# A change to a kernel

A Trainium2 kernel in raw Bass. Each change is traced through the code before it is run; then its result is given, and at the end why.

## The inputs

From the reference program:

~~~python
kernel_name = 'mk_seq_preln_d1_jaxref_r8_e2c8a8'
~~~

The reference program's inputs, by name, type and shape:

~~~text
L0_attn_x: float32 [8, 256, 128]
L0_attn_Wqkv: float32 [3072, 128]
L0_attn_bqkv: float32 [3072]
L0_attn_Wout: float32 [128, 1024]
L0_attn_bout: float32 [128]
L0_attn_rel_k_emb: float32 [129, 64]
L0_attn_rel_v_emb: float32 [129, 64]
L0_attn_alphas_raw: float32 [3, 16]
L0_ffn_base_w: float32 [128, 128]
L0_ffn_base_b: float32 [128]
L0_ffn_lora_A: float32 [128, 8]
L0_ffn_lora_B: float32 [8, 8, 128]
L0_ffn_router_w: float32 [8, 128]
L0_ffn_router_b: float32 [8]
~~~

## The kernel

This version passes the check below. Parts that the changes do not touch are left out, as marked.

~~~python
import numpy as np
import concourse.bass as bass
from concourse import mybir
from contextlib import ExitStack
def preln_attention_ffn(nc: bass.Bass, x_d, wqkv_d, bv_d, wout_d, bout_d, relk_d, relv_d, alphas_d,
                        wffn_d, bffn_d, lorab_d, out_d):
    f32, bf16 = mybir.dt.float32, mybir.dt.bfloat16
    ALU, ACT = mybir.AluOpType, mybir.ActivationFunctionType
    AX = mybir.AxisListType
    B, N, DIM = x_d.shape
    P = 128
    DH = relv_d.shape[1]
    VOCAB = relv_d.shape[0]
    MAXREL = (VOCAB - 1) // 2
    NP = wqkv_d.shape[0]
    H = 2 * NP
    ORDER = alphas_d.shape[1] // H
    TOPK = 32
    ROUNDS = TOPK // 8
    SCALE = DH ** -0.5
    E_ = 8
    R_ = lorab_d.shape[0] // E_
    SCALING = 16 / R_
    EPS = 1e-5
    T = N // P
    TILES = B * T
    HEADS = B * H
    BODY = 4
    ITS = HEADS // BODY
    LOW = -3.0e38
    WIN = 192
    EXT = 2 * P + MAXREL - 1
    EDGE0, EDGE1 = MAXREL - 1, P - 1
    FFN = DIM + E_ + R_
    LATE = P + 2 * ORDER
    xT_d = nc.dram_tensor("xT_scratch", (P, B * N), f32).ap()
    cols_d = nc.dram_tensor("cols_scratch", (P, NP * 4), f32).ap()
    late_d = nc.dram_tensor("late_scratch", (NP, LATE), f32).ap()
    band_d = [nc.dram_tensor(f"band_scratch{i}", (P, T * EXT), f32).ap() for i in range(BODY)]
    diag_d = [nc.dram_tensor(f"diag_scratch{i}", (P, T * 2 * P), f32).ap() for i in range(BODY)]
    ctx = ExitStack()
    with ctx:
        def sb(name, shape, dt=f32):
            return ctx.enter_context(nc.sbuf_tensor(name, shape, dt))
        def sem(name):
            return ctx.enter_context(nc.semaphore(name))
        ident = sb("ident", [P, P])
        ones = sb("ones", [P, P])
        tri0 = sb("tri0", [DH, DH])
        tri1 = sb("tri1", [P, P])
        relk = sb("relk", [P, VOCAB])
# ... lines 52 to 71 left out
        late = [sb(f"late{i}", [P, LATE]) for i in range(2)]
        q_sb = [sb(f"q_sb{i}", [P, N]) for i in range(2)]
        k_sb = [sb(f"k_sb{i}", [P, N + 2 * MAXREL]) for i in range(2)]
        v_sb = [sb(f"v_sb{i}", [P, T, P]) for i in range(2)]
        band = [sb(f"band{i}", [P, T * EXT]) for i in range(BODY)]
        skew = [sb(f"skew{i}", [P, T, WIN]) for i in range(BODY)]
# ... lines 78 to 83 left out
        a_sb = [sb(f"a_sb{i}", [P, T, N]) for i in range(BODY)]
        aT = [sb(f"aT{i}", [P, T, N]) for i in range(2)]
        diag = [sb(f"diag{i}", [P, T, P]) for i in range(BODY)]
        diagT = [sb(f"diagT{i}", [P, N]) for i in range(2)]
        tail0 = [sb(f"tail0_{i}", [DH, P]) for i in range(2)]
        tail1 = [sb(f"tail1_{i}", [P, P]) for i in range(2)]
        tailx = sb("tailx", [DH, DH])
        v1 = [sb(f"v1_{i}", [P, T, DH]) for i in range(2)]
        v2 = [sb(f"v2_{i}", [P, T, DH]) for i in range(2)]
        u1 = [sb(f"u1_{i}", [P, T, DH]) for i in range(2)]
        u2 = [sb(f"u2_{i}", [P, T, DH]) for i in range(2)]
        u3 = [sb(f"u3_{i}", [P, T, DH]) for i in range(2)]
# ... lines 96 to 116 left out
        def pb(name):
            return ctx.enter_context(nc.psum_tensor(name, [P, 512], f32))
        ps_s = [pb("ps_s0"), pb("ps_s1")]
        ps_t = [pb("ps_t0"), pb("ps_t1")]
        ps_qk, ps_p, ps_gv, ps_r = pb("ps_qk"), pb("ps_p"), pb("ps_gv"), pb("ps_r")
        ps_g, ps_v = ps_gv[:, 0:N], ps_gv[:, N:2 * N]
# ... lines 123 to 138 left out
        qk_ready, qk_saved = sem("qk_ready"), sem("qk_saved")
        v_ready, v_saved, v_biased = sem("v_ready"), sem("v_saved"), sem("v_biased")
        p_ready, band_saved, edges = sem("p_ready"), sem("band_saved"), sem("edges")
        band_out = [sem(f"band_out{i}") for i in range(BODY)]
        skew_in = [sem(f"skew_in{i}") for i in range(BODY)]
        s_ready = sem("s_ready")
# ... lines 145 to 147 left out
        normed = sem("normed")
        diag_out = [sem(f"diag_out{i}") for i in range(BODY)]
        diag_in = [sem(f"diag_in{i}") for i in range(BODY)]
        t_ready, t_saved = sem("t_ready"), sem("t_saved")
        g_ready, g_saved = sem("g_ready"), sem("g_saved")
        tails = sem("tails")
        r1_ready, r2_ready, r3_ready = sem("r1_ready"), sem("r2_ready"), sem("r3_ready")
        r1_saved, r2_saved, r3_saved = sem("r1_saved"), sem("r2_saved"), sem("r3_saved")
        u_done = sem("u_done")
# ... lines 157 to 171 left out
        def sweep(eng, slot):
            for it in (-1, 0, 1):
                for s in range(BODY):
                    slot(it, s)
            with eng.Fori(2, ITS - 2) as it:
                for s in range(BODY):
                    slot(it, s)
            for it in (ITS - 2, ITS - 1, ITS):
                for s in range(BODY):
                    slot(it, s)
        def there(it, s):
            return not isinstance(it, int) or 0 <= BODY * it + s < HEADS
        def wait(eng, semaphore, each, it, s):
            if not isinstance(it, int) or BODY * it + s >= 0:
                eng.wait_ge(semaphore, it * (BODY * each) + (s + 1) * each)
        def wait_pair(eng, semaphore, each, it, s):
            if not isinstance(it, int) or BODY * it + s >= 0:
                eng.wait_ge(semaphore, it * (2 * each) + (s // 2 + 1) * each)
        def wait_dma(eng, ring, it, s):
            if not isinstance(it, int) or BODY * it + s >= 0:
                eng.wait_ge(ring[s % BODY], it * 16 + (s // BODY + 1) * 16)
        def wait_pair_dma(eng, ring, each, it, s):
            if not isinstance(it, int) or BODY * it + s >= 0:
                p = s // 2
                eng.wait_ge(ring[p % 2], it * each + (p // 2 + 1) * each)
        def batches(eng, body):
            body(0)
            with eng.Fori(1, B) as b:
                body(b)
        def reach(eng, semaphore, value):
            if not isinstance(value, int) or value > 0:
                eng.wait_ge(semaphore, value)
        def settle(eng):
            eng.sem_inc(passed)
        CONSTS = 13
        @block.sync
        def _(sp):
            sp.dma_start(x_sb[:], x_d.rearrange("b (t p) d -> p (b t) d", p=P)).then_inc(x_in, 16)
            for dst, src in ((relk[0:DH, :], relk_d), (relk[DH:P, :], relk_d), (relv[:], relv_d[0:P, :]),
# ... lines 211 to 216 left out
                             (bffn[:], bffn_d.to_broadcast([P, DIM + E_])), (lorab[:], lorab_d)):
                sp.dma_start(dst, src).then_inc(consts_in, 16)
            sp.wait_ge(made, 6)
            for i in range(BODY):
                sp.dma_start(diag_d[i], zeros[:]).then_inc(scratch_zero, 16)
            sp.wait_ge(tables, 1)
            sp.dma_start(cols_d, colt[:].rearrange("p h c -> p (h c)")).then_inc(tables_out, 16)
# ... lines 224 to 229 left out
            def load_pair(it, s):
                par = (s // 2) % 2
                pair = it * 2 + s // 2
                hp, b = pair % NP, pair // NP
                wait_pair(sp, v_ready, 1, it, s - 4)
                settle(sp)
                wait_pair(sp, qk_saved, 4, it, s - 4)
                settle(sp)
                sp.dma_start(w_sb[par][:], wqkv_d[bass.ds(hp, 1), :, 0:3 * P].rearrange("h p c -> p (h c)")
                             ).then_inc(pair_in[par], 16)
                sp.dma_start(cols[par][:], cols_d[:, bass.ds(hp * 4, 4)]).then_inc(pair_in[par], 16)
                sp.dma_start(xT[par][:], xT_d[:, bass.ds(b * N, N)]).then_inc(pair_in[par], 16)
            def load_late(it, s):
                par = (s // 2) % 2
                hp = (it * 2 + s // 2) % NP
                wait_pair(sp, v_biased, 1, it, s - 4)
                settle(sp)
                wait(sp, u_done, 2, it, s - 3)
                settle(sp)
                sp.dma_start(late[par][:], late_d[bass.ds(hp, 1), :].to_broadcast([P, LATE])
                             ).then_inc(late_in[par], 16)
            load_pair(0, 0)
            def slot(it, s):
                if there(it, s - 1):
                    r = (s - 1) % BODY
                    wait(sp, normed, T, it, s - 1)
                    settle(sp)
                    wait_dma(sp, diag_in, it, s - 1 - BODY)
                    src = a_sb[r][:].rearrange("p t n -> p (t n)")
                    src = bass.AP(src.tensor, 0, [[T * N, P], [N + MAXREL, T], [1, WIN]])
                    dst = bass.AP(diag_d[r].tensor, MAXREL, [[T * 2 * P, P], [WIN, T], [1, WIN]])
                    sp.dma_start(dst, src).then_inc(diag_out[r], 16)
                if there(it, s + 2):
                    r = (s + 2) % BODY
                    wait_dma(sp, band_out, it, s + 2)
                    settle(sp)
                    wait(sp, s_ready, 1, it, s + 2 - BODY)
                    src = bass.AP(band_d[r].tensor, P - 1, [[T * EXT - 1, P], [EXT, T], [1, WIN]])
                    sp.dma_start(skew[r][:], src).then_inc(skew_in[r], 16)
                if there(it, s - 1):
                    r = (s - 1) % BODY
                    wait_dma(sp, diag_out, it, s - 1)
                    settle(sp)
                    wait(sp, g_ready, 1, it, s - 1 - BODY)
                    src = bass.AP(diag_d[r].tensor, 0, [[T * 2 * P + 1, P], [2 * P, T], [1, P]])
                    sp.dma_start(diag[r][:], src).then_inc(diag_in[r], 16)
                if s % 2 == 0 and there(it, s):
                    load_late(it, s)
                if there(it, s + 3):
                    r = (s + 3) % BODY
                    wait(sp, edges, 4, it, s + 3)
                    settle(sp)
                    wait_dma(sp, skew_in, it, s + 3 - BODY)
                    sp.dma_start(band_d[r], band[r][:]).then_inc(band_out[r], 16)
                if s % 2 == 0 and there(it, s + 6):
                    load_pair(it, s + 6)
            sweep(sp, slot)
            def send(b):
                for t in range(T):
                    reach(sp, o_done, b * T + (t + 1))
                    settle(sp)
                    sp.dma_start(out_d[bass.ds(b, 1), t * P:(t + 1) * P, :].rearrange("b p d -> p (b d)"),
                                 o_sb[t][:]).then_inc(out_sent[t], 16)
# ... lines 293 to 296 left out
        def _(pool):
            nc.gpsimd.memset(ones[:], 1.0).then_inc(made, 1)
            pool.wait_ge(made, 1)
            nc.gpsimd.affine_select(out=ident[:], in_=ones[:], compare_op=ALU.is_equal, fill=0.0, base=0,
                                    pattern=[[-1, P]], channel_multiplier=1).then_inc(made, 1)
# ... lines 302 to 305 left out
            for i in range(2):
                last = nc.gpsimd.memset(tail0[i][:], 0.0)
            last.then_inc(made, 1)
            nc.gpsimd.memset(zeros[:], 0.0).then_inc(made, 1)
            pool.wait_ge(x_in, 16)
            pool.wait_ge(consts_in, 16 * CONSTS)
            pool.wait_ge(made, 6)
            def slot(it, s):
                if there(it, s - 1):
                    r, par = (s - 1) % BODY, (s - 1) % 2
                    wait(pool, rinv_done, 1, it, s - 1)
                    settle(pool)
                    for t in range(T):
                        nc.gpsimd.tensor_scalar(a_sb[r][:, t, :], a_sb[r][:, t, :], rinv[par][:, t:t + 1], 1.0,
                                                ALU.mult, ALU.mult).then_inc(normed, 1)
                if there(it, s - 2):
                    par = s % 2
                    wait(pool, t_saved, 1, it, s - 2)
                    wait(pool, r1_ready, 1, it, s - 4)
                    wait(pool, tails, 4, it, s - 3)
                    nc.gpsimd.tensor_tensor(tail0[par][:, DH:P], aT[par][0:DH, 0, DH:P], tri0[:],
                                            ALU.mult).then_inc(tails, 1)
                    nc.gpsimd.tensor_tensor(tail1[par][:], aT[par][:, 0, P:2 * P], tri1[:],
                                            ALU.mult).then_inc(tails, 1)
                    nc.gpsimd.tensor_tensor(tailx[:], aT[par][0:DH, 1, P + DH:2 * P], tri0[:],
                                            ALU.mult).then_inc(tails, 1)
                    pool.wait_ge(tails, it * (4 * BODY) + (4 * (s - 2) + 3))
                    nc.gpsimd.tensor_tensor(tail1[par][0:DH, DH:P], tail1[par][0:DH, DH:P], tailx[:],
                                            ALU.add).then_inc(tails, 1)
                if there(it, s - 3):
                    par = (s - 3) % 2
                    wait(pool, u_done, 2, it, s - 3)
                    wait(pool, summed, 2, it, s - 4)
                    nc.gpsimd.tensor_tensor(u12[:], u1[par][:], u2[par][:], ALU.add).then_inc(summed, 1)
                    pool.wait_ge(summed, it * (2 * BODY) + (2 * (s - 3) + 1))
                    settle(pool)
                    nc.gpsimd.tensor_tensor(res[:, bass.ds(it * BODY + (s - 3), 1), :, :].rearrange("p k t d -> p (k t d)"),
                                            u12[:].rearrange("p t d -> p (t d)"),
                                            u3[par][:].rearrange("p t d -> p (t d)"), ALU.add).then_inc(summed, 1)
                if s % 2 == 1 and there(it, s - 1):
                    par = ((s - 1) // 2) % 2
                    wait_pair(pool, v_saved, 1, it, s - 1)
                    wait_pair_dma(pool, late_in, 16, it, s - 1)
                    nc.gpsimd.tensor_tensor(v_sb[par][:], v_sb[par][:],
                                            late[par][:, 0:P].unsqueeze(1).to_broadcast([P, T, P]),
                                            ALU.add).then_inc(v_biased, 1)
                if there(it, s + 3):
                    r = (s + 3) % BODY
                    wait(pool, band_saved, 1, it, s + 3)
                    settle(pool)
                    for t, left in ((0, EDGE0), (1, EDGE1)):
                        o, right = t * EXT, EXT - VOCAB - left
                        for a, n, c in ((o, left, o + left), (o + left + VOCAB, right, o + left + VOCAB - 1)):
                            nc.gpsimd.tensor_scalar(band[r][:, a:a + n], ones[:, 0:n], band[r][:, c:c + 1], 1.0,
                                                    ALU.mult, ALU.mult).then_inc(edges, 1)
            sweep(pool, slot)
            pool.wait_ge(xn_done, TILES)
            nc.gpsimd.tensor_tensor(x_sb[:], x_sb[:], bout[:].unsqueeze(1).to_broadcast([P, TILES, DIM]),
                                    ALU.add).then_inc(xb_done, 1)
            pool.wait_ge(summed, 2 * HEADS)
            def gather(b):
                for t in range(T):
                    reach(pool, rT_ready, (b - 1) * (2 * T) + (2 * t + 2))
                    nc.gpsimd.tensor_copy(rcur[t][:], res[:, bass.ds(b * H, H), t, :]).then_inc(rcur_done, 1)
            batches(pool, gather)
        @block.scalar
        def _(act):
            act.wait_ge(consts_in, 16 * CONSTS)
            nc.scalar.activation(late_sb[:, :, P:LATE], al_sb[:].rearrange("p (h c) -> p h c", h=NP), ACT.Exp,
                                 scale=-1.0).then_inc(alpha_exp, 1)
            act.wait_ge(dve_p, 2 * TILES + 1)
            nc.scalar.activation(std[:], mv[:, :, 1], ACT.Sqrt).then_inc(std_done, 1)
            for g in range(TILES // 4):
                act.wait_ge(xnT_ready, g + 1)
                nc.scalar.copy(xnT[:, g * 4 * P:(g + 1) * 4 * P], ps_s[g % 2][:]).then_inc(xnT_saved, 1)
            def slot(it, s):
                if there(it, s - 2):
                    par = s % 2
                    wait(act, g_ready, 1, it, s - 2)
                    wait(act, r1_ready, 1, it, s - 4)
                    nc.scalar.copy(diagT[par][:], ps_g).then_inc(g_saved, 1)
                if there(it, s):
                    par = s % 2
                    wait(act, nmax_done, 1, it, s)
                    wait(act, masked, T, it, s - 2)
                    for t in range(T):
                        nc.scalar.activation(e_sb[par][:, t, :], ps_s[par][:, t * N:(t + 1) * N], ACT.Exp,
                                             bias=nmax[par][:, t:t + 1], scale=1.0).then_inc(exp_done, 1)
                if there(it, s - 1):
                    par = (s - 1) % 2
                    wait(act, t_ready, 1, it, s - 1)
                    wait(act, r3_ready, 1, it, s - 3)
                    wait(act, tails, 4, it, s - 3)
                    nc.scalar.copy(aT[par][:].rearrange("p c n -> p (c n)"), ps_t[par][:]).then_inc(t_saved, 1)
                if there(it, s + 3):
                    r = (s + 3) % BODY
                    wait(act, p_ready, 1, it, s + 3)
                    wait_dma(act, band_out, it, s + 3 - BODY)
                    dst = bass.AP(band[r][:].tensor, EDGE0, [[T * EXT, P], [EXT + EDGE1 - EDGE0, T], [1, VOCAB]])
                    nc.scalar.copy(dst, ps_p[:, 0:T * VOCAB].rearrange("p (t c) -> p t c", t=T)).then_inc(band_saved, 1)
                def alpha(j):
                    c = P + (s % 2) * ORDER + j
                    return late[((s - 2) // 2) % 2][:, c:c + 1]
                flat = "p t d -> p (t d)"
                if there(it, s - 2):
                    par = s % 2
                    wait(act, r1_ready, 1, it, s - 2)
                    wait(act, summed, 2, it, s - 4)
                    if s % 2 == 0:
                        wait_pair_dma(act, late_in, 16, it, s - 2)
                    nc.scalar.copy(v1[par][:].rearrange(flat), ps_r[:, 0:P]).then_inc(r1_saved, 1)
                if s % 2 == 0 and there(it, s + 4):
                    par = (s // 2) % 2
                    wait_pair(act, qk_ready, 1, it, s + 4)
                    wait(act, s_ready, 1, it, s + 1)
                    c = cols[par]
                    nc.scalar.activation(q_sb[par][:], ps_qk[:, 0:N], ACT.Identity, bias=c[:, 0:1],
                                         scale=1.0).then_inc(qk_saved, 1)
                    for a, n, src, col in ((0, MAXREL, 0, 2), (MAXREL, N, 0, 1), (MAXREL + N, MAXREL, N - MAXREL, 3)):
                        nc.scalar.activation(k_sb[par][:, a:a + n], ps_qk[:, N + src:N + src + n], ACT.Identity,
                                             bias=c[:, col:col + 1], scale=SCALE).then_inc(qk_saved, 1)
                if there(it, s - 2):
                    par = s % 2
                    wait(act, r2_ready, 1, it, s - 2)
                    nc.scalar.copy(v2[par][:].rearrange(flat), ps_r[:, P:2 * P]).then_inc(r2_saved, 1)
                    wait(act, r1_saved, 1, it, s - 2)
                    nc.scalar.activation(u1[par][:].rearrange(flat), v1[par][:].rearrange(flat), ACT.Copy,
                                         scale=alpha(0)).then_inc(u_done, 1)
                if s % 2 == 1 and there(it, s + 1):
                    par = ((s + 1) // 2) % 2
                    wait_pair(act, v_ready, 1, it, s + 1)
                    wait(act, r1_ready, 1, it, s - 2)
                    nc.scalar.copy(v_sb[par][:].rearrange("p t d -> p (t d)"), ps_v).then_inc(v_saved, 1)
                if there(it, s - 2):
                    par = s % 2
                    wait(act, r3_ready, 1, it, s - 2)
                    nc.scalar.activation(u3[par][:].rearrange(flat), ps_r[:, 2 * P:3 * P], ACT.Copy,
                                         scale=alpha(2)).then_inc(r3_saved, 1)
                    wait(act, r2_saved, 1, it, s - 2)
                    nc.scalar.activation(u2[par][:].rearrange(flat), v2[par][:].rearrange(flat), ACT.Copy,
                                         scale=alpha(1)).then_inc(u_done, 1)
            sweep(act, slot)
            def save_res(b):
                for t in range(T):
                    for half in range(2):
                        reach(act, y_ready, (b - 1) * T + (t + 1))
                        act.wait_ge(rT_ready, b * (2 * T) + (2 * t + half + 1))
                        nc.scalar.copy(rT[t][:, half * NP // 2:(half + 1) * NP // 2, :].rearrange("p h n -> p (h n)"),
                                       ps_s[half][:]).then_inc(rT_saved, 1)
# ... lines 455 to 457 left out
            def second(b):
                for t in range(T):
                    act.wait_ge(ynT_ready, b * T + (t + 1))
                    nc.scalar.copy(ynT[t][:], ps_t[t][:, 0:P]).then_inc(ynT_saved, 1)
                    act.wait_ge(lmax_done, b * T + (t + 1))
                    nc.scalar.activation(gate[t][:], base[t][:, DIM:DIM + E_], ACT.Exp, bias=lmax[t][:, 0:1],
                                         scale=1.0, accum_out=gsum[t][:, 0:1]).then_inc(gate_exp, 1)
                    act.wait_ge(zT_ready, b * T + (t + 1))
                    nc.scalar.mul(zT[t][:], ps_t[t][0:E_ * R_, P:2 * P], SCALING).then_inc(zT_saved, 1)
            batches(act, second)
        @block.vector
        def _(dve):
            steps = [0]
            def own(ins):
                steps[0] += 1
                ins.then_inc(dve_p, 1)
                dve.wait_ge(dve_p, steps[0])
# ... lines 475 to 493 left out
            for t in range(T):
                last = nc.vector.memset(z_sb[t][:], 0.0)
            last.then_inc(tables, 1)
            dve.wait_ge(std_done, 1)
            own(nc.vector.reciprocal(rstd[:], std[:]))
# ... lines 499 to 501 left out
            STEPS = T * (2 * ROUNDS - 1)
            def slot(it, s):
                if not there(it, s):
                    return
                par, r = s % 2, s % BODY
                m = top8[par]
                def own_step(i):
                    dve.wait_ge(top_step, i + 1)
                wait(dve, s_ready, 1, it, s)
                settle(dve)
                if there(it, s - 1):
                    dve.wait_ge(top_step, STEPS)
                    dve.sem_clear(top_step)
                step = 0
                for n in range(ROUNDS):
                    for t in range(T):
                        src = ps_s[par][:, t * N:(t + 1) * N] if n == 0 else work[t][:, (n - 1) % 2, :]
                        if n:
                            own_step(step - T)
                        nc.vector.max(m[:, t, 8 * n:8 * n + 8], src).then_inc(top_step, 1)
                        step += 1
                    if n < ROUNDS - 1:
                        for t in range(T):
                            src = ps_s[par][:, t * N:(t + 1) * N] if n == 0 else work[t][:, (n - 1) % 2, :]
                            own_step(step - T)
                            nc.vector.match_replace(work[t][:, n % 2, :], m[:, t, 8 * n:8 * n + 8], src,
                                                    LOW).then_inc(top_step, 1)
                            step += 1
                    if n == 0:
                        wait(dve, exp_done, T, it, s - 2)
                        nc.vector.tensor_scalar(nmax[par][:], m[:, :, 0], -1.0, None, ALU.mult).then_inc(nmax_done, 1)
                wait(dve, exp_done, T, it, s)
                wait(dve, t_ready, 1, it, s - BODY)
                wait_dma(dve, diag_out, it, s - BODY)
                wait(dve, normed, T, it, s - 2)
                for t in range(T):
                    own_step(step - T + t)
                    nc.vector.scalar_tensor_tensor(a_sb[r][:, t, :], ps_s[par][:, t * N:(t + 1) * N],
                                                   m[:, t, TOPK - 1:TOPK], e_sb[par][:, t, :], ALU.is_ge, ALU.mult,
                                                   accum_out=rsum[par][:, t:t + 1]).then_inc(masked, 1)
                wait(dve, masked, T, it, s)
                nc.vector.reciprocal(rinv[par][:], rsum[par][:]).then_inc(rinv_done, 1)
# ... lines 544 to 546 left out
            def add_attention(b):
                for t in range(T):
# ... lines 549 to 559 left out
                    settle(dve)
                    nc.vector.tensor_copy(mv[:, bass.ds(i, 1), :].rearrange("p i d -> p (i d)"), agg[t][:]).then_inc(dve_p, 1)
                    dve.wait_ge(dve_p, b * (3 * T) + (base_steps + 3 * t + 3))
            batches(dve, add_attention)
            nc.vector.tensor_scalar(mv[:, :, 1], mv[:, :, 1], EPS, None, ALU.add).then_inc(y_stats, 1)
            dve.wait_ge(std2_done, 1)
            base2 = base_steps + 3 * TILES
            nc.vector.reciprocal(rstd[:], std[:]).then_inc(dve_p, 1)
            dve.wait_ge(dve_p, base2 + 1)
            def second(b):
                for t in range(T):
# ... lines 571 to 573 left out
                    nc.vector.tensor_scalar(yn[t][:], y, mv[:, bass.ds(i, 1), 0:1].rearrange("p i d -> p (i d)"),
                                            rstd[:, bass.ds(i, 1)], ALU.subtract, ALU.mult).then_inc(yn_done, 1)
                    dve.wait_ge(f_ready, b * T + (t + 1))
                    nc.vector.tensor_tensor(base[t][:, 0:DIM + E_], ps_f[t][:, 0:DIM + E_], bffn[:],
                                            ALU.add).then_inc(dve_p, 1)
                    nc.vector.tensor_copy(base[t][:, DIM + E_:FFN], ps_f[t][:, DIM + E_:FFN]).then_inc(dve_p, 1)
                    dve.wait_ge(dve_p, b * (3 * T) + (k0 + 2))
                    nc.vector.tensor_reduce(lmax[t][:], base[t][:, DIM:DIM + E_], AX.X, ALU.max, negate=True).then_inc(lmax_done, 1)
                    dve.wait_ge(gate_exp, b * T + (t + 1))
                    nc.vector.reciprocal(gsum[t][:, 1:2], gsum[t][:, 0:1]).then_inc(dve_p, 1)
                    dve.wait_ge(dve_p, b * (3 * T) + (k0 + 3))
                    nc.vector.tensor_scalar(gbf[t][:], gate[t][:], gsum[t][:, 1:2], None, ALU.mult).then_inc(f_saved, 1)
                    dve.wait_ge(f_saved, b * T + (t + 1))
                    nc.vector.tensor_tensor(z_sb[t][:, 0:E_ * R_].rearrange("p (e r) -> p e r", e=E_), gbf[t][:].unsqueeze(2).to_broadcast([P, E_, R_]),
                                            base[t][:, DIM + E_:FFN].unsqueeze(1).to_broadcast([P, E_, R_]),
                                            ALU.mult).then_inc(z_done, 1)
                    dve.wait_ge(l_ready, b * T + (t + 1))
                    nc.vector.tensor_tensor(base[t][:, 0:DIM], base[t][:, 0:DIM], y, ALU.add).then_inc(y_done, 1)
                    dve.wait_ge(y_done, b * T + (TILES + t + 1))
                    reach(dve, out_sent[t], b * 16)
                    nc.vector.tensor_tensor(o_sb[t][:], ps_y[t][:, 0:P], base[t][:, 0:DIM],
                                            ALU.add).then_inc(o_done, 1)
            batches(dve, second)
        @block.tensor
        def _(pe):
            mm, transpose = nc.tensor.matmul, nc.tensor.transpose
            pe.wait_ge(made, 6)
            for g in range(TILES // 4):
# ... lines 602 to 604 left out
                for i in range(4):
                    last = transpose(ps_s[g % 2][:, i * P:(i + 1) * P], xn[:, 4 * g + i, :], ident[:])
                last.then_inc(xnT_ready, 1)
            pe.wait_ge(xnT_saved, TILES // 4)
            pe.wait_ge(tables, 1)
            def slot(it, s):
                if there(it, s + 1):
                    j = s + 1
                    par, r, pair, h = j % 2, j % BODY, (j // 2) % 2, (j % 2) * DH
                    wait_dma(pe, skew_in, it, j)
                    wait(pe, masked, T, it, j - 2)
                    q, k, d = q_sb[pair], k_sb[pair], skew[r]
                    far = (MAXREL + N, 0)
                    near = (MAXREL, 2 * MAXREL)
                    for t in range(T):
# ... lines 620 to 624 left out
                        last = mm(ps_s[par][:, f:f + N - WIN], lhsT, k[h:h + DH, far[t]:far[t] + N - WIN],
                                  start=True, stop=True)
                    last.then_inc(s_ready, 1)
                if there(it, s - 2):
                    r = (s - 2) % BODY
                    wait_dma(pe, diag_in, it, s - 2)
                    wait(pe, g_saved, 1, it, s - 3)
                    if s % 2 == 0 and there(it, s):
                        wait_pair(pe, v_saved, 1, it, s)
                    for t in range(T):
                        last = transpose(ps_g[:, t * P:(t + 1) * P], diag[r][:, t, :], ident[:])
                    last.then_inc(g_ready, 1)
                if there(it, s - 1):
                    r, par = (s - 1) % BODY, (s - 1) % 2
                    wait(pe, normed, T, it, s - 1)
                    wait(pe, t_saved, 1, it, s - 3)
                    for c in range(T):
                        for t in range(T):
                            last = transpose(ps_t[par][:, c * N + t * P:c * N + (t + 1) * P],
                                             a_sb[r][:, t, c * P:(c + 1) * P], ident[:])
                    last.then_inc(t_ready, 1)
                if there(it, s + 3):
                    j = s + 3
                    pair, h = (j // 2) % 2, (j % 2) * DH
                    wait_pair(pe, qk_saved, 4, it, j)
                    wait(pe, band_saved, 1, it, j - 1)
                    for t in range(T):
                        last = mm(ps_p[:, t * VOCAB:(t + 1) * VOCAB], q_sb[pair][h:h + DH, t * P:(t + 1) * P],
                                  relk[h:h + DH, :], start=True, stop=True)
                    last.then_inc(p_ready, 1)
                def power(src, col, ready):
                    for t in range(T):
                        for c in range(T):
                            last = mm(ps_r[:, col + t * DH:col + (t + 1) * DH], aT[par][:, c, t * P:(t + 1) * P],
                                      src[:, c, :], start=(c == 0), stop=(c == T - 1))
                    last.then_inc(ready, 1)
                par = s % 2
                if there(it, s - 2):
                    j = s - 2
                    pair, h = (j // 2) % 2, (j % 2) * DH
                    wait(pe, t_saved, 1, it, j)
                    wait(pe, g_saved, 1, it, j)
                    wait(pe, tails, 4, it, j)
                    wait_pair(pe, v_biased, 1, it, j)
                    wait(pe, r3_saved, 1, it, j - 1)
                    for t in range(T):
                        out = ps_r[:, t * DH:(t + 1) * DH]
# ... lines 672 to 677 left out
                        else:
                            last = mm(out, tail1[par][:], tailv[:], start=False, stop=True)
                    last.then_inc(r1_ready, 1)
                if s % 2 == 0 and there(it, s + 4):
                    pair = (s // 2) % 2
                    wait_pair_dma(pe, pair_in, 48, it, s + 4)
                    wait_pair(pe, qk_saved, 4, it, s + 2)
                    mm(ps_qk[:, 0:N], w_sb[pair][:, 0:P], xT[pair][:], start=True, stop=True)
                    mm(ps_qk[:, N:2 * N], w_sb[pair][:, P:2 * P], xT[pair][:], start=True,
                       stop=True).then_inc(qk_ready, 1)
                if there(it, s - 2):
                    wait(pe, r1_saved, 1, it, s - 2)
                    power(v1[par], P, r2_ready)
                if s % 2 == 0 and there(it, s + 2):
                    pair = ((s + 2) // 2) % 2
                    wait_pair(pe, v_saved, 1, it, s)
                    wait(pe, g_saved, 1, it, s - 2)
                    for c in range(T):
                        last = mm(ps_v[:, c * P:(c + 1) * P], xT[pair][:, c * P:(c + 1) * P],
                                  w_sb[pair][:, 2 * P:3 * P], start=True, stop=True)
                    last.then_inc(v_ready, 1)
                if there(it, s - 2):
                    wait(pe, r2_saved, 1, it, s - 2)
                    power(v2[par], 2 * P, r3_ready)
            sweep(pe, slot)
            pe.wait_ge(r3_saved, HEADS)
            pe.wait_ge(masked, T * HEADS)
            def project(b):
                for t in range(T):
                    pe.wait_ge(rcur_done, b * T + (t + 1))
                    for half in range(2):
                        reach(pe, rT_saved, b * (2 * T) + (2 * t + half - 1))
                        for i in range(NP // 2):
                            h = half * NP // 2 + i
                            last = transpose(ps_s[half][:, i * P:(i + 1) * P],
                                             rcur[t][:, 2 * h:2 * h + 2, :].rearrange("p a d -> p (a d)"), ident[:])
                        last.then_inc(rT_ready, 1)
                    pe.wait_ge(rT_saved, b * (2 * T) + (2 * t + 2))
                    reach(pe, y_done, (b - 1) * T + (t + 1))
                    for h in range(NP):
                        last = mm(ps_y[t][:, 0:P], rT[t][:, h, :], wout[:, h, :],
                                  start=(h == 0), stop=(h == NP - 1))
                    last.then_inc(y_ready, 1)
            batches(pe, project)
            pe.wait_ge(y_done, TILES)
            def second(b):
                for t in range(T):
                    pe.wait_ge(yn_done, b * T + (t + 1))
                    transpose(ps_t[t][:, 0:P], yn[t][:], ident[:]).then_inc(ynT_ready, 1)
                    pe.wait_ge(ynT_saved, b * T + (t + 1))
                    mm(ps_f[t][:, 0:FFN], ynT[t][:], wffn[:], start=True, stop=True).then_inc(f_ready, 1)
                    pe.wait_ge(z_done, b * T + (t + 1))
                    transpose(ps_t[t][:, P:2 * P], z_sb[t][:], ident[:]).then_inc(zT_ready, 1)
                    pe.wait_ge(zT_saved, b * T + (t + 1))
                    mm(ps_y[t][:, 0:P], zT[t][:], lorab[:], start=True, stop=True).then_inc(l_ready, 1)
            batches(pe, second)
def kernel(L0_attn_x, L0_attn_Wqkv, L0_attn_bqkv, L0_attn_Wout, L0_attn_bout, L0_attn_rel_k_emb,
# ... lines 735 to 740 left out
        relk=L0_attn_rel_k_emb, relv=L0_attn_rel_v_emb, alphas=L0_attn_alphas_raw, bw=L0_ffn_base_w,
# ... lines 742 to 761 left out
    for name, a in ins.items():
        a = np.ascontiguousarray(a)
        arrays[f"in_{name}"] = a
        args.append(nc.dram_tensor(f"in_{name}", a.shape, mybir.dt.from_np(a.dtype), kind="ExternalInput").ap())
    args.append(nc.dram_tensor("out_0", f["x"].shape, mybir.dt.float32, kind="ExternalOutput").ap())
# ... lines 767 to 770 left out
~~~

## The check

Each version is built for the chip and then run in the instruction-level simulator with its race detector on. The run must end, and the outputs must be finite and agree with the reference within bounds. A version can fail by a data race, a semaphore race, a deadlock, NaN or inf, wrong values, a read of memory that it has not written, or a refusal by the build. The simulator fills memory that was never written with NaN and refuses most reads of bytes that still belong to an earlier tile. The race detector takes semaphore waits and drains, with what follows from them, as order. Queue order serves between TensorE's matmuls and transposes, except in the row-tile case below; on another engine it does not order a compute instruction's write after an earlier compute instruction's read, whatever the distance. It also counts as data races, when nothing orders them, two engines on one PSUM bank and 32-partition quadrant, reads included; two matmuls from different row tiles of one tiling mode into one bank and quadrant; and two Pool instructions in which different Q7 cores both read or both write the same 16 partitions, the cores being counted from each operand's start partition. A wait on an engine's compute instruction covers its earlier compute instructions. Most reads of SBUF or PSUM bytes last written under another tensor's name are refused, padding included.

## Change 1, to the kernel above

~~~diff
--- before.py
+++ after.py
@@ -259,20 +259,6 @@
                     src = bass.AP(src.tensor, 0, [[T * N, P], [N + MAXREL, T], [1, WIN]])
                     dst = bass.AP(diag_d[r].tensor, MAXREL, [[T * 2 * P, P], [WIN, T], [1, WIN]])
                     sp.dma_start(dst, src).then_inc(diag_out[r], 16)
-                if there(it, s + 2):
-                    r = (s + 2) % BODY
-                    wait_dma(sp, band_out, it, s + 2)
-                    settle(sp)
-                    wait(sp, s_ready, 1, it, s + 2 - BODY)
-                    src = bass.AP(band_d[r].tensor, P - 1, [[T * EXT - 1, P], [EXT, T], [1, WIN]])
-                    sp.dma_start(skew[r][:], src).then_inc(skew_in[r], 16)
-                if there(it, s - 1):
-                    r = (s - 1) % BODY
-                    wait_dma(sp, diag_out, it, s - 1)
-                    settle(sp)
-                    wait(sp, g_ready, 1, it, s - 1 - BODY)
-                    src = bass.AP(diag_d[r].tensor, 0, [[T * 2 * P + 1, P], [2 * P, T], [1, P]])
-                    sp.dma_start(diag[r][:], src).then_inc(diag_in[r], 16)
                 if s % 2 == 0 and there(it, s):
                     load_late(it, s)
                 if there(it, s + 3):
@@ -281,6 +267,20 @@
                     settle(sp)
                     wait_dma(sp, skew_in, it, s + 3 - BODY)
                     sp.dma_start(band_d[r], band[r][:]).then_inc(band_out[r], 16)
+                if there(it, s - 1):
+                    r = (s - 1) % BODY
+                    wait_dma(sp, diag_out, it, s - 1)
+                    settle(sp)
+                    wait(sp, g_ready, 1, it, s - 1 - BODY)
+                    src = bass.AP(diag_d[r].tensor, 0, [[T * 2 * P + 1, P], [2 * P, T], [1, P]])
+                    sp.dma_start(diag[r][:], src).then_inc(diag_in[r], 16)
+                if there(it, s + 3):
+                    r = (s + 3) % BODY
+                    wait_dma(sp, band_out, it, s + 3)
+                    settle(sp)
+                    wait(sp, s_ready, 1, it, s + 3 - BODY)
+                    src = bass.AP(band_d[r].tensor, P - 1, [[T * EXT - 1, P], [EXT, T], [1, WIN]])
+                    sp.dma_start(skew[r][:], src).then_inc(skew_in[r], 16)
                 if s % 2 == 0 and there(it, s + 6):
                     load_pair(it, s + 6)
             sweep(sp, slot)
@@ -318,20 +318,15 @@
                     for t in range(T):
                         nc.gpsimd.tensor_scalar(a_sb[r][:, t, :], a_sb[r][:, t, :], rinv[par][:, t:t + 1], 1.0,
                                                 ALU.mult, ALU.mult).then_inc(normed, 1)
-                if there(it, s - 2):
-                    par = s % 2
-                    wait(pool, t_saved, 1, it, s - 2)
-                    wait(pool, r1_ready, 1, it, s - 4)
-                    wait(pool, tails, 4, it, s - 3)
-                    nc.gpsimd.tensor_tensor(tail0[par][:, DH:P], aT[par][0:DH, 0, DH:P], tri0[:],
-                                            ALU.mult).then_inc(tails, 1)
-                    nc.gpsimd.tensor_tensor(tail1[par][:], aT[par][:, 0, P:2 * P], tri1[:],
-                                            ALU.mult).then_inc(tails, 1)
-                    nc.gpsimd.tensor_tensor(tailx[:], aT[par][0:DH, 1, P + DH:2 * P], tri0[:],
-                                            ALU.mult).then_inc(tails, 1)
-                    pool.wait_ge(tails, it * (4 * BODY) + (4 * (s - 2) + 3))
-                    nc.gpsimd.tensor_tensor(tail1[par][0:DH, DH:P], tail1[par][0:DH, DH:P], tailx[:],
-                                            ALU.add).then_inc(tails, 1)
+                if there(it, s + 3):
+                    r = (s + 3) % BODY
+                    wait(pool, band_saved, 1, it, s + 3)
+                    settle(pool)
+                    for t, left in ((0, EDGE0), (1, EDGE1)):
+                        o, right = t * EXT, EXT - VOCAB - left
+                        for a, n, c in ((o, left, o + left), (o + left + VOCAB, right, o + left + VOCAB - 1)):
+                            nc.gpsimd.tensor_scalar(band[r][:, a:a + n], ones[:, 0:n], band[r][:, c:c + 1], 1.0,
+                                                    ALU.mult, ALU.mult).then_inc(edges, 1)
                 if there(it, s - 3):
                     par = (s - 3) % 2
                     wait(pool, u_done, 2, it, s - 3)
@@ -349,15 +344,20 @@
                     nc.gpsimd.tensor_tensor(v_sb[par][:], v_sb[par][:],
                                             late[par][:, 0:P].unsqueeze(1).to_broadcast([P, T, P]),
                                             ALU.add).then_inc(v_biased, 1)
-                if there(it, s + 3):
-                    r = (s + 3) % BODY
-                    wait(pool, band_saved, 1, it, s + 3)
-                    settle(pool)
-                    for t, left in ((0, EDGE0), (1, EDGE1)):
-                        o, right = t * EXT, EXT - VOCAB - left
-                        for a, n, c in ((o, left, o + left), (o + left + VOCAB, right, o + left + VOCAB - 1)):
-                            nc.gpsimd.tensor_scalar(band[r][:, a:a + n], ones[:, 0:n], band[r][:, c:c + 1], 1.0,
-                                                    ALU.mult, ALU.mult).then_inc(edges, 1)
+                if there(it, s - 1):
+                    par = (s - 1) % 2
+                    wait(pool, t_saved, 1, it, s - 1)
+                    wait(pool, r1_ready, 1, it, s - 3)
+                    wait(pool, tails, 4, it, s - 2)
+                    nc.gpsimd.tensor_tensor(tail0[par][:, DH:P], aT[par][0:DH, 0, DH:P], tri0[:],
+                                            ALU.mult).then_inc(tails, 1)
+                    nc.gpsimd.tensor_tensor(tail1[par][:], aT[par][:, 0, P:2 * P], tri1[:],
+                                            ALU.mult).then_inc(tails, 1)
+                    nc.gpsimd.tensor_tensor(tailx[:], aT[par][0:DH, 1, P + DH:2 * P], tri0[:],
+                                            ALU.mult).then_inc(tails, 1)
+                    pool.wait_ge(tails, it * (4 * BODY) + (4 * (s - 1) + 3))
+                    nc.gpsimd.tensor_tensor(tail1[par][0:DH, DH:P], tail1[par][0:DH, DH:P], tailx[:],
+                                            ALU.add).then_inc(tails, 1)
             sweep(pool, slot)
             pool.wait_ge(xn_done, TILES)
             nc.gpsimd.tensor_tensor(x_sb[:], x_sb[:], bout[:].unsqueeze(1).to_broadcast([P, TILES, DIM]),
@@ -379,11 +379,21 @@
                 act.wait_ge(xnT_ready, g + 1)
                 nc.scalar.copy(xnT[:, g * 4 * P:(g + 1) * 4 * P], ps_s[g % 2][:]).then_inc(xnT_saved, 1)
             def slot(it, s):
+                def alpha(j):
+                    c = P + (s % 2) * ORDER + j
+                    return late[((s - 2) // 2) % 2][:, c:c + 1]
+                flat = "p t d -> p (t d)"
                 if there(it, s - 2):
                     par = s % 2
                     wait(act, g_ready, 1, it, s - 2)
                     wait(act, r1_ready, 1, it, s - 4)
                     nc.scalar.copy(diagT[par][:], ps_g).then_inc(g_saved, 1)
+                if there(it, s + 3):
+                    r = (s + 3) % BODY
+                    wait(act, p_ready, 1, it, s + 3)
+                    wait_dma(act, band_out, it, s + 3 - BODY)
+                    dst = bass.AP(band[r][:].tensor, EDGE0, [[T * EXT, P], [EXT + EDGE1 - EDGE0, T], [1, VOCAB]])
+                    nc.scalar.copy(dst, ps_p[:, 0:T * VOCAB].rearrange("p (t c) -> p t c", t=T)).then_inc(band_saved, 1)
                 if there(it, s):
                     par = s % 2
                     wait(act, nmax_done, 1, it, s)
@@ -391,22 +401,6 @@
                     for t in range(T):
                         nc.scalar.activation(e_sb[par][:, t, :], ps_s[par][:, t * N:(t + 1) * N], ACT.Exp,
                                              bias=nmax[par][:, t:t + 1], scale=1.0).then_inc(exp_done, 1)
-                if there(it, s - 1):
-                    par = (s - 1) % 2
-                    wait(act, t_ready, 1, it, s - 1)
-                    wait(act, r3_ready, 1, it, s - 3)
-                    wait(act, tails, 4, it, s - 3)
-                    nc.scalar.copy(aT[par][:].rearrange("p c n -> p (c n)"), ps_t[par][:]).then_inc(t_saved, 1)
-                if there(it, s + 3):
-                    r = (s + 3) % BODY
-                    wait(act, p_ready, 1, it, s + 3)
-                    wait_dma(act, band_out, it, s + 3 - BODY)
-                    dst = bass.AP(band[r][:].tensor, EDGE0, [[T * EXT, P], [EXT + EDGE1 - EDGE0, T], [1, VOCAB]])
-                    nc.scalar.copy(dst, ps_p[:, 0:T * VOCAB].rearrange("p (t c) -> p t c", t=T)).then_inc(band_saved, 1)
-                def alpha(j):
-                    c = P + (s % 2) * ORDER + j
-                    return late[((s - 2) // 2) % 2][:, c:c + 1]
-                flat = "p t d -> p (t d)"
                 if there(it, s - 2):
                     par = s % 2
                     wait(act, r1_ready, 1, it, s - 2)
@@ -414,6 +408,16 @@
                     if s % 2 == 0:
                         wait_pair_dma(act, late_in, 16, it, s - 2)
                     nc.scalar.copy(v1[par][:].rearrange(flat), ps_r[:, 0:P]).then_inc(r1_saved, 1)
+                if there(it, s - 1):
+                    par = (s - 1) % 2
+                    wait(act, t_ready, 1, it, s - 1)
+                    wait(act, r3_ready, 1, it, s - 3)
+                    wait(act, tails, 4, it, s - 3)
+                    nc.scalar.copy(aT[par][:].rearrange("p c n -> p (c n)"), ps_t[par][:]).then_inc(t_saved, 1)
+                if there(it, s - 2):
+                    par = s % 2
+                    wait(act, r2_ready, 1, it, s - 2)
+                    nc.scalar.copy(v2[par][:].rearrange(flat), ps_r[:, P:2 * P]).then_inc(r2_saved, 1)
                 if s % 2 == 0 and there(it, s + 4):
                     par = (s // 2) % 2
                     wait_pair(act, qk_ready, 1, it, s + 4)
@@ -426,24 +430,20 @@
                                              bias=c[:, col:col + 1], scale=SCALE).then_inc(qk_saved, 1)
                 if there(it, s - 2):
                     par = s % 2
-                    wait(act, r2_ready, 1, it, s - 2)
-                    nc.scalar.copy(v2[par][:].rearrange(flat), ps_r[:, P:2 * P]).then_inc(r2_saved, 1)
+                    wait(act, r3_ready, 1, it, s - 2)
+                    nc.scalar.activation(u3[par][:].rearrange(flat), ps_r[:, 2 * P:3 * P], ACT.Copy,
+                                         scale=alpha(2)).then_inc(r3_saved, 1)
                     wait(act, r1_saved, 1, it, s - 2)
                     nc.scalar.activation(u1[par][:].rearrange(flat), v1[par][:].rearrange(flat), ACT.Copy,
                                          scale=alpha(0)).then_inc(u_done, 1)
+                    wait(act, r2_saved, 1, it, s - 2)
+                    nc.scalar.activation(u2[par][:].rearrange(flat), v2[par][:].rearrange(flat), ACT.Copy,
+                                         scale=alpha(1)).then_inc(u_done, 1)
                 if s % 2 == 1 and there(it, s + 1):
                     par = ((s + 1) // 2) % 2
                     wait_pair(act, v_ready, 1, it, s + 1)
                     wait(act, r1_ready, 1, it, s - 2)
                     nc.scalar.copy(v_sb[par][:].rearrange("p t d -> p (t d)"), ps_v).then_inc(v_saved, 1)
-                if there(it, s - 2):
-                    par = s % 2
-                    wait(act, r3_ready, 1, it, s - 2)
-                    nc.scalar.activation(u3[par][:].rearrange(flat), ps_r[:, 2 * P:3 * P], ACT.Copy,
-                                         scale=alpha(2)).then_inc(r3_saved, 1)
-                    wait(act, r2_saved, 1, it, s - 2)
-                    nc.scalar.activation(u2[par][:].rearrange(flat), v2[par][:].rearrange(flat), ACT.Copy,
-                                         scale=alpha(1)).then_inc(u_done, 1)
             sweep(act, slot)
             def save_res(b):
                 for t in range(T):
@@ -608,6 +608,31 @@
             pe.wait_ge(xnT_saved, TILES // 4)
             pe.wait_ge(tables, 1)
             def slot(it, s):
+                def power(src, col, ready):
+                    for t in range(T):
+                        for c in range(T):
+                            last = mm(ps_r[:, col + t * DH:col + (t + 1) * DH], aT[par][:, c, t * P:(t + 1) * P],
+                                      src[:, c, :], start=(c == 0), stop=(c == T - 1))
+                    last.then_inc(ready, 1)
+                par = s % 2
+                if there(it, s - 2):
+                    r = (s - 2) % BODY
+                    wait_dma(pe, diag_in, it, s - 2)
+                    wait(pe, g_saved, 1, it, s - 3)
+                    if s % 2 == 0 and there(it, s):
+                        wait_pair(pe, v_saved, 1, it, s)
+                    for t in range(T):
+                        last = transpose(ps_g[:, t * P:(t + 1) * P], diag[r][:, t, :], ident[:])
+                    last.then_inc(g_ready, 1)
+                if there(it, s + 3):
+                    j = s + 3
+                    pair, h = (j // 2) % 2, (j % 2) * DH
+                    wait_pair(pe, qk_saved, 4, it, j)
+                    wait(pe, band_saved, 1, it, j - 1)
+                    for t in range(T):
+                        last = mm(ps_p[:, t * VOCAB:(t + 1) * VOCAB], q_sb[pair][h:h + DH, t * P:(t + 1) * P],
+                                  relk[h:h + DH, :], start=True, stop=True)
+                    last.then_inc(p_ready, 1)
                 if there(it, s + 1):
                     j = s + 1
                     par, r, pair, h = j % 2, j % BODY, (j // 2) % 2, (j % 2) * DH
@@ -625,40 +650,6 @@
                         last = mm(ps_s[par][:, f:f + N - WIN], lhsT, k[h:h + DH, far[t]:far[t] + N - WIN],
                                   start=True, stop=True)
                     last.then_inc(s_ready, 1)
-                if there(it, s - 2):
-                    r = (s - 2) % BODY
-                    wait_dma(pe, diag_in, it, s - 2)
-                    wait(pe, g_saved, 1, it, s - 3)
-                    if s % 2 == 0 and there(it, s):
-                        wait_pair(pe, v_saved, 1, it, s)
-                    for t in range(T):
-                        last = transpose(ps_g[:, t * P:(t + 1) * P], diag[r][:, t, :], ident[:])
-                    last.then_inc(g_ready, 1)
-                if there(it, s - 1):
-                    r, par = (s - 1) % BODY, (s - 1) % 2
-                    wait(pe, normed, T, it, s - 1)
-                    wait(pe, t_saved, 1, it, s - 3)
-                    for c in range(T):
-                        for t in range(T):
-                            last = transpose(ps_t[par][:, c * N + t * P:c * N + (t + 1) * P],
-                                             a_sb[r][:, t, c * P:(c + 1) * P], ident[:])
-                    last.then_inc(t_ready, 1)
-                if there(it, s + 3):
-                    j = s + 3
-                    pair, h = (j // 2) % 2, (j % 2) * DH
-                    wait_pair(pe, qk_saved, 4, it, j)
-                    wait(pe, band_saved, 1, it, j - 1)
-                    for t in range(T):
-                        last = mm(ps_p[:, t * VOCAB:(t + 1) * VOCAB], q_sb[pair][h:h + DH, t * P:(t + 1) * P],
-                                  relk[h:h + DH, :], start=True, stop=True)
-                    last.then_inc(p_ready, 1)
-                def power(src, col, ready):
-                    for t in range(T):
-                        for c in range(T):
-                            last = mm(ps_r[:, col + t * DH:col + (t + 1) * DH], aT[par][:, c, t * P:(t + 1) * P],
-                                      src[:, c, :], start=(c == 0), stop=(c == T - 1))
-                    last.then_inc(ready, 1)
-                par = s % 2
                 if there(it, s - 2):
                     j = s - 2
                     pair, h = (j // 2) % 2, (j % 2) * DH
@@ -678,6 +669,18 @@
                         else:
                             last = mm(out, tail1[par][:], tailv[:], start=False, stop=True)
                     last.then_inc(r1_ready, 1)
+                if there(it, s - 1):
+                    r, par = (s - 1) % BODY, (s - 1) % 2
+                    wait(pe, normed, T, it, s - 1)
+                    wait(pe, t_saved, 1, it, s - 3)
+                    for c in range(T):
+                        for t in range(T):
+                            last = transpose(ps_t[par][:, c * N + t * P:c * N + (t + 1) * P],
+                                             a_sb[r][:, t, c * P:(c + 1) * P], ident[:])
+                    last.then_inc(t_ready, 1)
+                if there(it, s - 2):
+                    wait(pe, r1_saved, 1, it, s - 2)
+                    power(v1[par], P, r2_ready)
                 if s % 2 == 0 and there(it, s + 4):
                     pair = (s // 2) % 2
                     wait_pair_dma(pe, pair_in, 48, it, s + 4)
@@ -686,8 +689,8 @@
                     mm(ps_qk[:, N:2 * N], w_sb[pair][:, P:2 * P], xT[pair][:], start=True,
                        stop=True).then_inc(qk_ready, 1)
                 if there(it, s - 2):
-                    wait(pe, r1_saved, 1, it, s - 2)
-                    power(v1[par], P, r2_ready)
+                    wait(pe, r2_saved, 1, it, s - 2)
+                    power(v2[par], 2 * P, r3_ready)
                 if s % 2 == 0 and there(it, s + 2):
                     pair = ((s + 2) // 2) % 2
                     wait_pair(pe, v_saved, 1, it, s)
@@ -696,9 +699,6 @@
                         last = mm(ps_v[:, c * P:(c + 1) * P], xT[pair][:, c * P:(c + 1) * P],
                                   w_sb[pair][:, 2 * P:3 * P], start=True, stop=True)
                     last.then_inc(v_ready, 1)
-                if there(it, s - 2):
-                    wait(pe, r2_saved, 1, it, s - 2)
-                    power(v2[par], 2 * P, r3_ready)
             sweep(pe, slot)
             pe.wait_ge(r3_saved, HEADS)
             pe.wait_ge(masked, T * HEADS)
~~~

### Trace

1. The hunks, in order.
 - SP: the skew load moves behind the `band_d` store and advances from head s+2 to s+3; the diag load moves behind the store. Touched: `skew`, `diag`, `band_out`, `skew_in`, `diag_in`.
 - Pool: the edges block moves up. The tails block moves to the slot's end and advances from head s-2 to s-1 (`tail0`, `tail1`, `tailx`, `aT`).
 - ACT: `alpha` and `flat` move to the top; the band copy precedes the exponentials; the `aT` copy follows the `v1` copy; the `v2` copy is earlier; u3 comes before u1 and u2.
 - PE: `power` and `par = s % 2` move to the top. The new order is g(s-2), p(s+3), s(s+1), r1(s-2), t(s-1), r2, qk(s+4), r3, v(s+2). Touched: `ps_gv`, `ps_p`, `ps_s`, `ps_r`, `ps_t`, `ps_qk`.

2. SP: does storing and then loading head s+3 in one slot stall? The store waits `edges` of s+3, which Pool issues in its slot s after the band copy in ACT slot s. That copy waits `p_ready` of s+3, from PE slot s, and PE's `skew_in` wait is for s+1, loaded in SP slot s-2. The load's `wait_dma(sp, band_out, it, s + 3)` covers the store's full count, so DRAM is written first. `wait(sp, s_ready, 1, it, s + 3 - BODY)` names head s-1, the previous user of that ring slot, done in PE slot s-2. For head 4, s is 1, the load waits `band_out[0]` for 32 and `s_ready` for 1. This closes.

3. The diag load: `diag_out` of s-1 is waited for in full, and `g_ready` of s-5 frees the slot. g(s-2) needs the load from SP slot s-1. No cycle arises here.

4. Pool tails for head s-1: `t_saved` of s-1 comes from ACT slot s, whose `aT` copy follows the `v1` copy of s-2. That copy waits `r1_ready` of s-2, and r1 needs `tails` of s-2, made in Pool slot s-1. The chain runs backwards through slots, so it ends. The own wait for head 1 at (0, 2) is 4*(2-1)+3 = 7: four from head 0 plus three. `r1_ready` of s-3 guards reuse of the same-parity tail buffers, provided that r1 reads its own parity. The PE order must settle that.

5. ACT: the `aT` copy waits `r3_ready` and `tails` of s-3, the previous head of that parity. r3 of s-3 was issued in PE slot s-1. The band copy frees its source through `p_ready` and its target through `band_out` of s-1, from SP slot s-4. In the regrouped u block each scale still reads `late` at `(s - 2) // 2`, and `r1_saved` and `r2_saved` are waited for before u1 and u2. No stall appears.

6. PE banks: r1 waits `r3_saved` of j-1, r2 waits `r1_saved`, r3 waits `r2_saved`, so `ps_r` alternates properly with ACT. For `ps_gv`, an even slot's g waits `v_saved` of s, and v(s+2) waits `g_saved` of s-2. In an odd slot ACT reads `ps_v` after `r1_ready` of s-2, issued after g(s-2); the next g, in an even slot, waits `v_saved`. These close.

7. Which value has `par` when r1 runs? At the top stands `par = s % 2`. The block for s+1 then does `par, r, pair, h = j % 2, j % BODY, (j // 2) % 2, (j % 2) * DH` with j = s+1. The r1 block sets only `j` and `pair, h`; no line there resets `par`. Previously `par = s % 2` stood after the s+1 and s-1 blocks. Now, wherever head s+1 exists, r1 runs with (s+1) % 2. Then the t block sets `par = (s - 1) % 2`, the same wrong parity, which holds for both `power` calls; the closure also takes `aT[par]` from it.

8. First trip by hand: r1 first runs at it = 0, s = 2, j = 0. The top gives par = 0, then the s+1 block (head 3) gives par = 1. The printed line `last = mm(out, tail1[par][:], tailv[:], start=False, stop=True)` reads `tail1[1]`. Lines 672 to 677 are left out; the printed line suffices. The waits passed are for head 0: `tails` at 4, `t_saved` at 1, `g_saved` at 1. Head 0's data are in `tail1[0]`.

9. Has anything written `tail1[1]` by then? The printed initial memset covers only `tail0`; lines 302 to 305 are left out. `made` reaches 6 with ones, ident, tail0 and zeros printed, so two increments remain, fitting the otherwise unproduced `tri0` and `tri1`. The printed writer of `tail1[1]` is Pool's tails block for head 1 at (0, 2), behind `t_saved` at 2. That needs `t_ready` of head 1, which PE issues after this r1, and ACT reaches the copy only after `r1_ready` at 1. So the write is certainly later, and it is ordered: this is no race, but a read of unwritten SBUF on every schedule.

10. Step 4's proviso therefore fails. Further on in slot 2, `power(v1[par], P, r2_ready)` reads `v1[1]`, which head 1 writes only in ACT slot 3, and `aT[1]`. ACT writes `aT[1]` after `t_ready` of head 1, while PE's only wait there is `r1_saved` at 1, which precedes that copy on ACT. Nothing orders the pair: a data race too, met after r1. A middle trip, slot (2, 1), gives r1 par 0 instead of 1, another head's tails. At the last slots, once s+1 no longer exists, r1's `par` is right, yet the t block still spoils `power` at head HEADS-2; only the last head is clean.

11. Weighing: the earliest fault, certain on every schedule, is the r1 matmul of head 0 taking `tail1[1]` before any write. The `aT[1]` race and wrong heads follow. The unwritten bytes hold NaN, so the failure might be reported as NaN; the direct description is a read of never-written memory. The expectation is a failure there.

Verdict before the run: it reads memory that it has not written, or goes out of bounds (chance of passing: 2 in 100).

### Result

The version read memory that it had not written, or went out of bounds.

~~~text
RuntimeError: Attempt to read data for sbuf tensor aT1 (id: 67) accessed memory that's uninitialized
~~~

## Trying a fix

Step 7 found this fault. `aT1` (id: 67) is `aT[1]`, selected by its wrong `par` for head 0; likely a left-out r1 line reads it before `tail1[1]`. A repair must supply `s % 2` before r1 and again after the t block, leaving left-out uses of s+1's `par` alone.

~~~diff
--- before.py
+++ after.py
@@ -654,4 +654,5 @@
                     j = s - 2
                     pair, h = (j // 2) % 2, (j % 2) * DH
+                    par = s % 2
                     wait(pe, t_saved, 1, it, j)
                     wait(pe, g_saved, 1, it, j)
@@ -680,4 +681,5 @@
                     last.then_inc(t_ready, 1)
                 if there(it, s - 2):
+                    par = s % 2
                     wait(pe, r1_saved, 1, it, s - 2)
                     power(v1[par], P, r2_ready)
~~~

Both r1 and `power` then take head s-2's parity; nothing between r2 and r3 rebinds `par`. The waits on `t_saved`, `g_saved`, `tails`, `r1_saved` and `r2_saved` cover those buffers. No instruction or semaphore count changes. The remaining risk is a fault in the new order that the early failure hid. Tails for s-1 need r1 of s-3, and r1 of s-2 needs tails from Pool slot s-1, so no cycle appears. Chance of passing: 91 in 100.

The patched version passed the check.

The pass confirms that parity taken from `s % 2` before r1 and after the t block cures the fault; the patched version was not run on a chip. No wait is added and the new order stays whole, so nothing is given up. The read that the try places in a left-out r1 line is a guess, which the pass does not settle. By the printed lines, the `par = s % 2` at the top of PE's slot could now go, untested.

## Why change 1 failed

One rule decides the case: a matmul may not read SBUF that was never written. It comes from the check. In the first kernel `par = s % 2` stood after both blocks that rebind the name, the one for s+1 and the one for s-1, and that protected the same uses. By the code a chip would be harmed: almost every head would multiply another head's tiles or a stale copy (not run).

The trace in hindsight. The forecast of a failure was right. Steps 7 and 8 decided it. Step 11 is false in "the earliest fault, certain on every schedule, is the r1 matmul of head 0 taking `tail1[1]`": another buffer of the same wrong parity was refused first. The result alone does not settle whether r1 or `power` made the read. The printed `tail1` line runs before `power`, so a read by `power` would need `tail1[1]` to have been written in left-out lines, against step 9. The race on `aT[1]` in step 10 follows from the code and was not reported; the patched version lacks it, since `power` then reads `aT[0]` in that slot. Steps 8 and 9 met left-out lines; step 9's count of `made` (four printed, two left) agrees with the printed lines.

To carry over. When blocks of a Python-traced slot are reordered, list every assignment of a shared name such as `par` and follow its value, closures included, to each use in the new order.
